# A change to a kernel

A Trainium2 kernel in Tile for eight cores. Each change is traced through the code before it is run; then its result is given, and at the end why.

## The inputs

From the reference program:

~~~python
kernel_name = 'mk_conv_preact_d2_conv_nhwc256_f8c1e7'
~~~

The reference program's inputs, by name, type and shape, before any split over the cores:

~~~text
x: bfloat16 [1, 128, 256, 256]
L0_conv_ln_w: bfloat16 [128, 256, 256]
L0_conv_ln_b: bfloat16 [128, 256, 256]
L0_conv_wq: bfloat16 [256, 128]
L0_conv_wk: bfloat16 [256, 128]
L0_conv_wv: bfloat16 [256, 128]
L0_conv_wb: bfloat16 [4, 128]
L0_conv_wg_w: bfloat16 [256, 128]
L0_conv_wg_b: bfloat16 [256]
L0_conv_wrep_w: bfloat16 [128, 256]
L0_conv_wrep_b: bfloat16 [128]
L1_conv_nonbatched_bias: bfloat16 [1, 8, 256, 256]
L1_conv_Wq: bfloat16 [256, 256]
L1_conv_Wk: bfloat16 [256, 256]
L1_conv_Wv: bfloat16 [256, 256]
L1_conv_Wg: bfloat16 [256, 256]
L1_conv_gating_bias: bfloat16 [256]
L1_conv_Wo: bfloat16 [256, 256]
L1_conv_bo: bfloat16 [256]
~~~

## The kernel

This version passes the check below. Parts that the changes do not touch are left out, as marked.

~~~python
import concourse.bass as bass
import concourse.tile as tile
from concourse import mybir
from concourse.libnrt import ArmIdentity
from concourse.masks import make_identity
from concourse.kernels.custom_comms.mesh import (
    tile_mesh_allgather_device,
    tile_mesh_alltoall_device,
)
from concourse.kernels.custom_comms.operand import get_peer_info
dt = mybir.dt
ACT = mybir.ActivationFunctionType
ALU = mybir.AluOpType
AX = mybir.AxisListType
NB_MAX = 48.0
BIAS_MAX = 30.0
REC_MAX = 1e18
REC_MIN = 1e-33
BF, FH, F32, FR = dt.bfloat16, dt.float16, dt.float32, dt.float32r
GROUPS = [list(range(8))]
CORE3 = ("core_a", "core_b", "hbm")
ROWS = 32
CH = 16
def input_shard_spec():
    return {
        "x": (None, None, CORE3, None),
        "L0_conv_ln_w": (None, CORE3, None),
        "L0_conv_ln_b": (None, CORE3, None),
    }
def kernel(tc, ins, outs):
    nc = tc.nc
    out = outs[0]
    PE, DVE, SC, POOL = nc.tensor, nc.vector, nc.scalar, nc.gpsimd
    stage = nc.dram_tensor("gather_stage", [8, CH, 256, 256], BF)
    with tc.sbuf_pool(name="const", bufs=1) as cp:
        id_b = cp.tile([128, 128], BF, name="id_b")
        id_h = cp.tile([128, 128], FH, name="id_h")
        ones_b = cp.tile([128, 128], BF, name="ones_b")
        ones_n = cp.tile([128, 128], BF, name="ones_n")
        POOL.memset(ones_n[:], 2.0**-18)
        DVE.memset(ones_b[:], 1.0)
        make_identity(nc, id_b[:])
        make_identity(nc, id_h[:])
        shift = cp.tile([128, 1], F32, name="shift")
        DVE.memset(shift[:], -20.0)
        shift1 = cp.tile([128, 1], F32, name="shift1")
        DVE.memset(shift1[:], 20.0)
        w1 = {n: cp.tile([128, 2, 256], BF, name="w1_" + n) for n in ("q", "k", "v", "g", "o")}
        nbT = cp.tile([128, 8, 2, 256], BF, name="nbT")
        gb1 = cp.tile([128, 2], F32, name="gb1")
        bo1 = cp.tile([128, 2], F32, name="bo1")
        bn2 = cp.tile([128, 2, 8, 6], F32, name="bn2")
        recs = cp.tile([128, 2 * ROWS, 4], F32, name="recs")
        lw = cp.tile([128, ROWS, 256], BF, name="lw", tag="A")
        raw1 = cp.tile([128, 13, 2, 256], BF, name="raw1")
        gbr = cp.tile([128, 4], BF, name="gbr")
        blk = cp.tile([128, 128], F32, name="blk")
# ... lines 58 to 63 left out
        Mp = [cp.tile([128, 2, 4, 32], BF, name=f"Mp{a}") for a in range(4)]
        for m in Mp:
            POOL.memset(m[:], 0.0)
        dummy = cp.tile([128, 2], F32, name="dummy")
        rmax = cp.tile([128, 2], F32, name="rmax")
        nbmax = cp.tile([128, 9], F32, name="nbmax")
        doubts = cp.tile([128, 4], F32, name="doubts")
        flag = cp.tile([128, 1], mybir.dt.int32, name="flag")
        ones_f = cp.tile([128, 128], F32, name="ones_f")
# ... lines 73 to 77 left out
        ):
            def bank(shape, dtype=F32, name="m"):
                return ps.tile(shape, dtype, name=name, tag="m", bufs=4)
            def pair_bank(shape, name="S"):
                return ps.tile(shape, F32, name=name, tag="S", bufs=2)
            x = lp.tile([128, ROWS, 256], BF, name="x")
            lb = lp.tile([128, ROWS, 256], BF, name="lb", tag="B")
            with tc.manual_schedule(engines={mybir.EngineType.SP}):
# ... lines 86 to 90 left out
                wqT = lp.tile([128, 256], FH, name="wqT")
                wkT = lp.tile([128, 256], FH, name="wkT")
                wgT = lp.tile([128, 256], FH, name="wgT")
                wvT = lp.tile([128, 256], FH, name="wvT")
                wbT = lp.tile([128, 4], FH, name="wbT")
                wrT = lp.tile([128, 2, 128], BF, name="wrT")
# ... lines 97 to 100 left out
                raw["wr"] = lp.tile([128, 256], BF, name="raw_wr")
                gb0 = lp.tile([128, 2], BF, name="gb0")
                gb0h = lp.tile([128, 2], F32, name="gb0h")
                rb0 = lp.tile([128, 128], BF, name="rb0")
                acc = [bank([128, 512], name=f"acc{a}") for a in range(2)]
                for t in range(16):
                    sq = wp.tile([128, 512], BF, name="sq", bufs=3)
                    xc = x[:, 2 * t : 2 * t + 2].rearrange("p r j -> p (r j)")
                    if t % 2:
                        SC.activation(sq[:], xc, ACT.Square)
                    else:
                        DVE.tensor_tensor(sq[:], xc, xc, ALU.mult)
                    PE.matmul(acc[0][:], ones_n[:], xc, start=t == 0, stop=t == 15)
                    PE.matmul(acc[1][:], ones_n[:], sq[:], start=t == 0, stop=t == 15)
                st = lp.tile([128, 64], F32, name="st")
# ... lines 116 to 122 left out
                stall = lp.tile([128, 8, 64], F32, name="stall", tag="ga")
                tile_mesh_allgather_device(tc, stall[:], st[:], "R p f -> S p R f", replica_groups=GROUPS)
                DVE.tensor_copy(lb[:, 16:24, :8], stall[:, :, :8])
                raw["wb"] = lp.tile([4, 128], BF, name="raw_wb")
# ... lines 127 to 129 left out
                for n in ("wv", "wg_w", "wq", "wk"):
                    raw[n] = lp.tile([128, 2, 128], BF, name="raw_" + n)
# ... lines 132 to 143 left out
            tot = lp.tile([128, 64], F32, name="tot")
            DVE.tensor_reduce(tot[:], stall[:].rearrange("p r f -> p f r"), AX.X, ALU.add)
            mean, ex2 = tot[:, :32], tot[:, 32:]
            var = lp.tile([128, 32], F32, name="var")
            u = lp.tile([128, 32], F32, name="u")
            ratio = lp.tile([128, 32], F32, name="ratio")
            lnv = lp.tile([128, 1], F32, name="lnv")
            ma = lp.tile([128, 32], F32, name="ma")
# ... lines 152 to 159 left out
            sd, u = u, lp.tile([128, 32], F32, name="u2")
            DVE.reciprocal(u[:], sd[:])
            DVE.scalar_tensor_tensor(ma[:], mean, -1.0, u[:], ALU.mult, ALU.mult)
            xl = lp.tile([128, ROWS * 256], FH, name="xl")
            xl3 = xl[:].rearrange("p (r j) -> p r j", j=256)
            tn = lp.tile([128, ROWS, 256], F32, name="tn", tag="V0")
            bloc = lp.tile([128, 2, 4, ROWS], FH, name="bloc")
            pbias = [bank([128, ROWS, 4], name="pbias") for _ in range(2)]
            wrp = lp.tile([128, 4, 64], BF, name="wrp")
            def centre(g):
                js = slice(8 * g, 8 * g + 8)
                if g < 16:
                    SC.activation(
                        tn[:, :, js], x[:, :, js], ACT.Identity, bias=ma[:, g : g + 1], scale=u[:, g : g + 1]
                    )
                else:
                    DVE.tensor_scalar(
                        tn[:, :, js], x[:, :, js], mean[:, g : g + 1], u[:, g : g + 1], ALU.subtract, ALU.mult
                    )
            def affine(j0, j1, op):
                js = slice(j0, j1)
                if j0 >= 160:
                    if op == 0:
                        POOL.tensor_tensor(tn[:, :, js], tn[:, :, js], lw[:, :, js], ALU.mult)
                    else:
                        for rs in (slice(16, 32), slice(0, 16)):
                            POOL.tensor_tensor(xl3[:, rs, js], tn[:, rs, js], lb[:, rs, js], ALU.add)
                elif op == 0:
                    DVE.tensor_tensor(xl3[:, :, js], tn[:, :, js], lw[:, :, js], ALU.mult)
                else:
                    for rs in (slice(16, 32), slice(0, 16)):
                        DVE.tensor_tensor(xl3[:, rs, js], xl3[:, rs, js], lb[:, rs, js], ALU.add)
            def warm_up(j0):
                for t in range(4):
                    wb = bank([128, 512], name="warm1")
                    PE.matmul(wb[:], id_h[:], xl3[:, 8 * t : 8 * t + 8, j0 : j0 + 64], start=True, stop=True)
            def weights():
                for n, dst, sc in (("wq", wqT, 0.125), ("wk", wkT, 1.0), ("wv", wvT, 1.0), ("wg_w", wgT, 1.0)):
                    pt = bank([128, 256], BF)
                    for t in range(2):
                        PE.transpose(pt[:, t * 128 : t * 128 + 128], raw[n][:, t], id_b[:])
                    SC.activation(dst[:], pt[:], ACT.Copy, scale=sc)
            def weights_out():
                DVE.tensor_scalar(gb0h[:], gb0[:], 0.5, None, ALU.mult)
                DVE.tensor_copy(wrp[:], raw["wr"][:].rearrange("o (c h) -> o h c", h=4))
                pt = bank([128, 2, 128], BF)
                for t in range(2):
                    PE.transpose(pt[:, t], wrp[:, 2 * t : 2 * t + 2].rearrange("o h c -> o (h c)"), id_b[:])
                DVE.tensor_copy(wrT[:], pt[:])
            def pair_bias(jt):
                for r in range(ROWS):
                    k0 = 256 * r + 128 * jt
                    PE.matmul(pbias[jt][:, r], xl[:, k0 : k0 + 128], wbT[:], start=True, stop=True)
                DVE.tensor_copy(bloc[:, jt], pbias[jt][:].rearrange("p r h -> p h r"))
            def values(r, how):
                n = 2 if how == "two" else 1
                if n == 2:
                    pv = pair_bank([128, 2, 2, 256], name="pv")[:]
                else:
                    pv = bank([128, 1, 2, 256], name="pv1")[:]
                for q in range(n):
                    for jt in range(2):
                        k0 = 256 * (r + q) + 128 * jt
                        PE.matmul(pv[:, q, jt], xl[:, k0 : k0 + 128], wvT[:], start=True, stop=True)
                dst = vx[:, r : r + n, :, :, :64].rearrange("p q t h c -> p (q t) h c")
                src = pv.rearrange("p q t (h c) -> p (q t) h c", h=4)
                if how == "dve":
                    DVE.tensor_copy(dst, src)
                else:
                    SC.copy(dst, src)
            EVERY = {
                mybir.EngineType.PE, mybir.EngineType.Activation, mybir.EngineType.DVE, mybir.EngineType.Pool,
            }
            with tc.manual_schedule(engines=EVERY):
                for g in range(26):
                    centre(g + 20 if g < 6 else g - 6)
                for g in range(26, 32):
                    centre(g)
# ... lines 238 to 247 left out
                affine(128, 160, 1)
                SC.activation(dummy[:], u[:, :2], ACT.Exp, scale=0.0)
                pt = bank([128, 4], BF)
                PE.transpose(pt[:], raw["wb"][:], id_b[:4, :4])
                SC.copy(wbT[:], pt[:])
                weights()
                warm_up(0)
                pair_bias(0)
                pair_bias(1)
                vx = lp.tile([128, ROWS, 2, 4, 65], FH, name="vx", tag="V0")
                POOL.memset(vx[:, :, :, :, 64:65], 2.0)
                ball = lp.tile([128, 8, 256], FH, name="ball", tag="ga")
# ... lines 260 to 262 left out
            def prepare(k):
                if k < 5:
                    pt = bank([128, 2, 2, 128], BF)
                    for jt in range(2):
                        for t in range(2):
                            PE.transpose(pt[:, jt, t], raw1[:, 8 + k, t, 128 * jt : 128 * jt + 128], id_b[:])
                    SC.copy(w1["qkvgo"[k]][:], pt[:].rearrange("p j t e -> p j (t e)"))
                elif k < 13:
                    h = k - 5
# ... lines 272 to 277 left out
                    if h % 4:
                        SC.activation(nbT[:, h], pt[:], ACT.Exp)
                    else:
                        SC.copy(nbT[:, h], pt[:])
            top = lp.tile([128, 2], F32, name="top")
            DVE.tensor_reduce(
                top[:, 1:2], bloc[:].rearrange("p t h r -> p (t h r)"), AX.X, ALU.max, apply_absolute_value=True
            )
            DVE.tensor_scalar(doubts[:, 1:2], top[:, 1:2], BIAS_MAX, None, ALU.is_gt)
            DVE.tensor_scalar(gb1[:], gbr[:, :2], 0.5, None, ALU.mult)
            DVE.tensor_copy(bo1[:], gbr[:, 2:])
            biasT = lp.tile([128, 2, 256], FH, name="biasT")
            biasE = lp.tile([128, 4, 2, 256], BF, name="biasE")
            def expand(h):
                src = ball[:].rearrange("p R (t h r) -> p h t R r", t=2, h=4)[:, h]
                if h == 0:
                    DVE.tensor_copy(biasT[:].rearrange("p t (R r) -> p t R r", R=8), src)
                else:
                    SC.activation(biasE[:, h].rearrange("p t (R r) -> p t R r", R=8), src, ACT.Exp)
            x1 = cp.tile([128, 2, 8, 2, CH, 16], FH, name="x1", tag="A")
            N0 = 2 * ROWS
            qs, ks, gts, Ps, os_, ogs = {}, {}, {}, {}, {}, {}
            qk = lp.tile([128, 2, 2, 2, 512], FR, name="qk", tag="B")
            Xs = []
            def swap(h):
                if h == 0:
                    Xs.append(cp.tile([128, 2, 8, 2, CH, 16], FH, name="X", tag="X"))
                X = Xs[0]
                tile_mesh_alltoall_device(
                    tc,
                    X[:, h].rearrange("p s j c i -> p s (j c i)"),
                    x1[:, h].rearrange("p s j c i -> p s (j c i)"),
                    replica_groups=GROUPS,
                )
            def gate(rr, g):
                if g == 0:
                    gts[rr] = wp.tile([128, 2, 512], FH, name="gT", bufs=6)
                pg = bank([128, 512], name="pg")
                PE.matmul(
                    pg[:], wgT[:, 128 * g : 128 * g + 128], xl[:, 512 * rr : 512 * rr + 512], start=True, stop=True
                )
                SC.activation(gts[rr][:, g], pg[:], ACT.Tanh, bias=gb0h[:, g : g + 1], scale=0.5)
            def project(rr, part):
                if part == 0:
# ... lines 322 to 329 left out
                if part % 2:
                    SC.copy(dst[:, g], pq[:])
                else:
                    DVE.tensor_copy(dst[:, g], pq[:])
            def scores(u):
                r, g = u // 2, u % 2
                qT, kT, c0 = qs[r // 2], ks[r // 2], 256 * (r % 2)
                S = pair_bank([128, 2, 2, 256])
                if g == 0:
                    PE.matmul(S[:, 0], id_h[:], biasT[:], start=True, stop=False)
                for kt in range(2):
                    for b in range(2):
                        pp = slice(64 * b, 64 * b + 64)
                        PE.matmul(
                            S[:, b, kt],
                            kT[pp, g, c0 + 128 * kt : c0 + 128 * kt + 128],
                            qT[pp, g, c0 : c0 + 256],
                            start=b + g > 0,
                            stop=b + g > 0 or kt == 1,
                        )
                Ps[u] = wp.tile([128, 2, 2, 256], BF, name="P", bufs=4)
                SC.activation(Ps[u][:], S[:], ACT.Exp, bias=shift[:])
            def scale(u):
                POOL.tensor_tensor(Ps[u][:, 1], Ps[u][:, 1], biasE[:, 2 * (u % 2) + 1], ALU.mult)
                if u % 2 == 1:
                    DVE.tensor_tensor(Ps[u][:, 0], Ps[u][:, 0], biasE[:, 2], ALU.mult)
            def average(u):
                r, g = u // 2, u % 2
                P = Ps.pop(u)
                if g == 0:
                    os_[r] = wp.tile([128, 2, 4, 64], FH, name="o")
                O = bank([128, 2, 2, 65], name="O")
                for qt in range(2):
                    for b in range(2):
                        for kt in range(2):
                            PE.matmul(
                                O[:, qt, b],
                                P[:, b, kt, 128 * qt : 128 * qt + 128],
                                vx[:, r, kt, 2 * g + b],
                                start=kt == 0,
                                stop=kt == 1,
                            )
                rec = recs[:, u].rearrange("p (t b) -> p t b", t=2)
                DVE.reciprocal(rec, O[:, :, :, 64])
                return O
            def divide(u, O):
                r, g = u // 2, u % 2
                rec = recs[:, u].rearrange("p (t b) -> p t b", t=2)
                DVE.tensor_tensor(
                    os_[r][:, :, 2 * g : 2 * g + 2],
                    O[:, :, :, :64],
                    rec.unsqueeze(3).to_broadcast([128, 2, 2, 64]),
                    ALU.mult,
                )
            def turn(r):
                o = os_.pop(r)
                oT = bank([128, 2, 256], FH, name="oT")
                for g in range(2):
                    for qt in range(2):
                        PE.transpose(
                            oT[:, g, 128 * qt : 128 * qt + 128],
                            o[:, qt, 2 * g : 2 * g + 2].rearrange("p h c -> p (h c)"),
                            id_h[:],
                        )
                ogs[r] = wp.tile([128, 2, 256], FH, name="og")
# ... lines 395 to 397 left out
            def finish_row(r):
                og = ogs.pop(r)
                y = bank([128, 2, 128], name="y")
                for jt in range(2):
                    js = slice(128 * jt, 128 * jt + 128)
                    PE.matmul(y[:, jt], og[:, 0, js], wrT[:, 0], start=True, stop=False)
                    PE.matmul(y[:, jt], og[:, 1, js], wrT[:, 1], start=False, stop=False)
                    PE.matmul(y[:, jt], x[:, r, js], id_b[:], start=False, stop=True)
                DVE.tensor_tensor(
                    x1[:, r // 16, :, :, :, r % 16].rearrange("p s t c -> p t s c"),
# ... lines 408 to 414 left out
            ALL = {
                mybir.EngineType.PE, mybir.EngineType.Activation, mybir.EngineType.DVE, mybir.EngineType.Pool,
            }
            with tc.manual_schedule(engines=ALL):
# ... lines 419 to 428 left out
                    gate(0, g)
                values(8, "two")
                for r in (10, 11):
                    values(r, "dve")
                for g in range(2):
                    gate(1, g)
                expand(0)
                scores(0)
                expand(1)
                scale(0)
                expand(3)
                expand(2)
                for u in range(N0 + 4):
                    if u + 1 < N0:
                        scores(u + 1)
                    if 0 <= u - 1 < N0:
                        O = average(u - 1)
                    if u // 4 + 1 < ROWS // 2:
# ... lines 447 to 477 left out
        ):
            def bank(shape, dtype=F32, name="m"):
                return ps.tile(shape, dtype, name=name, tag="m", bufs=4)
            mvx = lp.tile([128, 5], F32, name="mvx")
            mv = mvx[:, :4].rearrange("p (a b) -> p a b", a=2)
            DVE.tensor_reduce(mvx[:, 4:5], doubts[:, 1:4], AX.X, ALU.add)
            tmp = lp.tile([128, 2], F32, name="tmp")
# ... lines 485 to 488 left out
            mva = lp.tile([128, 8, 5], F32, name="mva")
# ... lines 490 to 493 left out
            X = Xs[0]
            ms = lp.tile([128, 5], F32, name="ms")
# ... lines 496 to 498 left out
            gs = lp.tile([128, 2, 2], F32, name="gs")
            DVE.tensor_copy(gs[:], pst[:])
            rj = lp.tile([128, 2], F32, name="rj")
# ... lines 502 to 507 left out
            SC.activation(rj[:], rj[:], ACT.Sqrt)
            SC.activation(dummy[:], rj[:], ACT.Exp, scale=0.0)
            sd, rj = rj, lp.tile([128, 2], F32, name="rj2")
            DVE.reciprocal(rj[:], sd[:])
            V = lp.tile([128, CH, 2, 8, 33], FH, name="V")
            POOL.memset(V[:, :, :, :, 32:33], 2.0)
            xn = lp.tile([128, 2, CH, 256], FH, name="xn")
            def normalise(c0, c1):
                for jt in range(2):
                    for h in range(2):
                        DVE.tensor_scalar(
                            xn[:, jt, c0:c1].rearrange("p c (s h i) -> p h s c i", s=8, h=2)[:, h],
                            X[:, h, :, jt, c0:c1],
                            gs[:, jt, 0:1],
                            rj[:, jt : jt + 1],
                            ALU.subtract,
                            ALU.mult,
                        )
            widen = lp.tile([128, 2, 128], FH, name="widen")
            offset = lp.tile([128, 2, 128], F32, name="offset")
            row = lp.tile([128, 256], F32, name="row")
            def residual():
                for jt in range(2):
                    POOL.tensor_scalar(widen[:, jt], id_h[:], sd[:, jt : jt + 1], None, ALU.mult)
                    POOL.tensor_scalar(
                        offset[:, jt], ones_f[:], gs[:, jt, 0:1], bo1[:, jt : jt + 1], ALU.mult, ALU.add
                    )
                    POOL.tensor_tensor(ident[:, jt], ones_f[:], id_h[:], ALU.mult)
            def residual_row():
                pr = bank([128, 256], name="pr")
                for jt in range(2):
                    PE.matmul(
                        pr[:, 128 * jt : 128 * jt + 128], offset[:, jt], ident[:, jt], start=True, stop=True
                    )
                SC.copy(row[:], pr[:])
            ident = lp.tile([128, 2, 128], F32, name="ident")
            with tc.collective(replica_groups=GROUPS, shared_outs=[stage[:]], sems=8, alternate_barrier_sems=True) as cc:
# ... lines 545 to 563 left out
                def arms():
                    for arm in tc.SwitchCoreId([mybir.EngineType.Pool], n=128):
                        rank = arm.logical % 8
                        yield arm, rank, arm.logical - rank
                def send(c, ot):
                    for arm, rank, base in arms():
                        if c == 0:
                            cc.wait_entry_barrier(synchronizes=[stage[:]])
                        if rank:
# ... lines 573 to 580 left out
                            )
                        else:
                            nc.gpsimd.dma_start(out[0, c].rearrange("(t p) j -> p t j", p=128), ot[:])
                def collect(b):
# ... lines 585 to 597 left out
                N1 = 4 * CH
                qs, ks, gs_, Mss, Ps, Os, os_, ogs, recs1 = {}, {}, {}, {}, {}, {}, {}, {}, {}
                def where(n):
                    return n // 4, (n // 2) % 2, n % 2
                def project(c2, part):
                    if part == 0:
                        qs[c2] = wp.tile([128, 2, 2, 256], FR, name="qT1", bufs=3)
                        ks[c2] = wp.tile([128, 2, 2, 256], FR, name="kT1", bufs=3)
                        gs_[c2] = wp.tile([128, 2, 2, 256], FH, name="gT1", bufs=3)
                    if part < 6:
# ... lines 608 to 619 left out
                        if n == "q":
                            SC.activation(d, pq[:], ACT.Copy, scale=32.0**-0.5)
                        elif n == "k":
                            SC.copy(d, pq[:])
                        else:
                            SC.activation(d, pq[:], ACT.Tanh, bias=gb1[:, e : e + 1], scale=0.5)
                    else:
                        c = 2 * c2 + part - 6
                        pv = bank([128, 2, 256], name="pv")
                        for it in range(2):
                            for jt in range(2):
# ... lines 631 to 636 left out
                                )
                        SC.copy(V[:, c, :, :, :32], pv[:].rearrange("p t (h d) -> p t h d", h=8))
                def scores(n1, n2):
                    two = n2 is not None and 0 <= n2 < N1
                    one = n1 is not None and n1 < N1
                    S1, S2 = [None] * 2, [None] * 2
                    if two:
                        c, g, hp = where(n2)
                        for b in range(2):
                            S2[b] = ps.tile([128, 2, 256], F32, name="S2", tag="S2", bufs=2)
                            if b + hp == 0:
                                PE.matmul(S2[b][:], id_b[:], nbT[:, 4 * g + 2 * hp + b], start=True, stop=False)
                        Ms = Mss[n2 // 2]
                        for b in range(2):
                            pp = slice(32 * (2 * hp + b), 32 * (2 * hp + b) + 32)
                            PE.matmul(
                                S2[b][:],
                                ones_b[pp, :],
                                Ms[pp].unsqueeze(1).to_broadcast([32, 2, 256]),
                                start=b + hp > 0,
                                stop=False,
                                tile_position=(32 * (2 * hp + b), 0),
                            )
                    if one:
                        for b in range(2):
                            S1[b] = ps.tile([128, 2, 256], F32, name="S1", tag="S1", bufs=2)
                    for t in range(2):
# ... lines 664 to 675 left out
                        if two:
                            c, g, hp = where(n2)
                            for b in range(2):
                                pp = slice(32 * (2 * hp + b), 32 * (2 * hp + b) + 32)
                                PE.matmul(
                                    S2[b][:, t],
                                    ks[c // 2][pp, g, c % 2, 128 * t : 128 * t + 128],
                                    qs[c // 2][pp, g, c % 2],
                                    start=False,
                                    stop=t == 1,
                                    tile_position=(32 * (2 * hp + b), 0),
                                )
                    if two:
                        P = Ps[n2] = wp.tile([128, 2, 2, 256], BF, name="P1", bufs=5)
                        SC.activation(P[:, 1], S2[1][:], ACT.Exp, bias=shift1[:])
                        POOL.tensor_tensor(P[:, 1], P[:, 1], nbT[:, 4 * g + 2 * hp + 1], ALU.mult)
                        if hp:
                            SC.activation(P[:, 0], S2[0][:], ACT.Exp, bias=shift1[:])
                        else:
                            SC.activation(P[:, 0], S2[0][:], ACT.Exp)
                    if one:
                        c, g, hp = where(n1)
                        m = Mp[(n1 // 2) % 4]
                        for b in range(2):
                            DVE.tensor_reduce(m[:, :, 2 * hp + b, 0], S1[b][:], AX.X, ALU.max, negate=True)
                def scale(n):
                    c, g, hp = where(n)
                    if hp:
                        POOL.tensor_tensor(Ps[n][:, 0], Ps[n][:, 0], nbT[:, 4 * g + 2], ALU.mult)
                def turn_max(G):
                    MT = bank([128, 256], BF, name="MT")
                    m = Mp[G % 4]
                    for qt in range(2):
                        PE.transpose(
                            MT[:, 128 * qt : 128 * qt + 128], m[:, qt].rearrange("p h e -> p (h e)"), id_b[:]
                        )
                    Mss[G] = wp.tile([128, 256], BF, name="Ms")
                    SC.copy(Mss[G][:], MT[:])
                def average(n):
                    c, g, hp = where(n)
                    P = Ps.pop(n)
                    if g == 0 and hp == 0:
                        os_[c] = wp.tile([128, 2, 256], FH, name="o1")
                    if hp == 0:
                        Os[n // 2] = bank([128, 2, 4, 33], name="O")
                    O = Os[n // 2]
                    for qt in range(2):
                        for b in range(2):
                            for kt in range(2):
                                PE.matmul(
                                    O[:, qt, 2 * hp + b],
                                    P[:, b, kt, 128 * qt : 128 * qt + 128],
                                    V[:, c, kt, 4 * g + 2 * hp + b],
                                    start=kt == 0,
                                    stop=kt == 1,
                                )
                    if hp == 1:
                        rec = wp.tile([128, 2, 4], F32, name="rec1")
                        DVE.reciprocal(rec[:], O[:, :, :, 32])
                        recs1[n // 2] = rec
                def divide(n):
                    c, g, hp = where(n)
                    if hp == 1:
                        O, rec = Os.pop(n // 2), recs1.pop(n // 2)
                        DVE.tensor_tensor(
                            os_[c][:, :, 128 * g : 128 * g + 128].rearrange("p t (h d) -> p t h d", h=4),
                            O[:, :, :, :32],
                            rec[:].unsqueeze(3).to_broadcast([128, 2, 4, 32]),
                            ALU.mult,
                        )
                def turn(c):
                    o = os_.pop(c)
                    oT = bank([128, 2, 256], FH, name="oT")
                    for g in range(2):
                        for qt in range(2):
                            PE.transpose(
                                oT[:, g, 128 * qt : 128 * qt + 128], o[:, qt, 128 * g : 128 * g + 128], id_h[:]
                            )
                    ogs[c] = wp.tile([128, 2, 256], FH, name="og1")
                    DVE.scalar_tensor_tensor(ogs[c][:], gs_[c // 2][:, :, c % 2], 1.0, oT[:], ALU.add, ALU.mult)
                def finish_channel(c):
                    og = ogs.pop(c)
                    ot = wp.tile([128, 2, 256], BF, name="ot", bufs=3)
                    y = bank([128, 2, 256], name="y")
                    for it in range(2):
                        isl = slice(128 * it, 128 * it + 128)
                        PE.matmul(y[:, it], og[:, 0, isl], w1["o"][:, 0], start=True, stop=False)
                        PE.matmul(y[:, it], og[:, 1, isl], w1["o"][:, 1], start=False, stop=False)
                        for jt in range(2):
                            PE.matmul(
                                y[:, it, 128 * jt : 128 * jt + 128],
                                xn[:, jt, c, isl],
                                widen[:, jt],
                                start=False,
                                stop=jt == 1,
                            )
# ... lines 772 to 814 left out
def exact(tc, ins, out):
    nc = tc.nc
    PE, DVE, SC, POOL = nc.tensor, nc.vector, nc.scalar, nc.gpsimd
    stage = nc.dram_tensor("gather_exact", [8, 8, 128, 1024], BF)
    with tc.sbuf_pool(name="x_const", bufs=1) as cp:
        id_b = cp.tile([128, 128], BF, name="id_b")
        id_h = cp.tile([128, 128], FH, name="id_h")
        ones_b = cp.tile([128, 128], BF, name="ones_b")
        make_identity(nc, id_b[:])
        make_identity(nc, id_h[:])
        DVE.memset(ones_b[:], 1.0)
        w1 = {n: cp.tile([128, 2, 256], BF, name="w1_" + n) for n in ("q", "k", "v", "g", "o")}
        Mp = [cp.tile([128, 2, 4, 32], BF, name=f"Mp{a}") for a in range(4)]
        for m in Mp:
            POOL.memset(m[:], 0.0)
        gb1 = cp.tile([128, 2], F32, name="gb1")
        bo1 = cp.tile([128, 256], BF, name="bo1")
        x1 = cp.tile([128, 8, 2, CH, ROWS], FH, name="x1")
        bn2 = cp.tile([128, 2, 8, 6], F32, name="bn2")
# ... lines 834 to 837 left out
        ):
            def bank(shape, dtype=F32, name="m"):
                return ps.tile(shape, dtype, name=name, tag="m", bufs=4)
            def pair_bank(shape, name="S"):
                return ps.tile(shape, F32, name=name, tag="S", bufs=2)
            x = lp.tile([128, ROWS, 256], BF, name="x")
            for t in range(4):
                nc.sync.dma_start(x[:, 8 * t : 8 * t + 8], ins["x"][0, :, 8 * t : 8 * t + 8])
            wqT = lp.tile([128, 256], FR, name="wqT")
            wkT = lp.tile([128, 256], FR, name="wkT")
            wgT = lp.tile([128, 256], FR, name="wgT")
            wvT = lp.tile([128, 256], FR, name="wvT")
            wbT = lp.tile([128, 4], FR, name="wbT")
            wrT = lp.tile([128, 2, 128], BF, name="wrT")
            raw = {}
            for n in ("wq", "wk", "wv", "wg_w"):
                raw[n] = lp.tile([128, 2, 128], BF, name="raw_" + n)
                nc.scalar.dma_start(raw[n][:], ins["L0_conv_" + n][:].rearrange("(t p) c -> p t c", p=128))
            raw["wb"] = lp.tile([4, 128], BF, name="raw_wb")
            nc.scalar.dma_start(raw["wb"][:], ins["L0_conv_wb"][:, :])
            raw["wr"] = lp.tile([128, 256], BF, name="raw_wr")
            nc.scalar.dma_start(raw["wr"][:], ins["L0_conv_wrep_w"][:, :])
            gb0 = lp.tile([128, 2], BF, name="gb0")
            nc.scalar.dma_start(gb0[:], ins["L0_conv_wg_b"][:].rearrange("(t p) -> p t", p=128))
            gb0h = lp.tile([128, 2], F32, name="gb0h")
            DVE.tensor_scalar(gb0h[:], gb0[:], 0.5, None, ALU.mult)
            rb0 = lp.tile([128, 128], BF, name="rb0")
# ... lines 865 to 874 left out
            wrp = lp.tile([128, 4, 64], BF, name="wrp")
# ... lines 876 to 880 left out
            for t in range(16):
                sq = wp.tile([128, 512], BF, name="sq")
# ... lines 883 to 886 left out
            st = lp.tile([128, 64], F32, name="st")
# ... lines 888 to 894 left out
            stall = lp.tile([128, 8, 64], F32, name="stall", tag="ga")
            tile_mesh_allgather_device(tc, stall[:], st[:], "R p f -> S p R f", replica_groups=GROUPS)
            tot = lp.tile([128, 64], F32, name="tot")
# ... lines 898 to 900 left out
            var = lp.tile([128, 32], F32, name="var")
            u = lp.tile([128, 32], F32, name="u")
            ratio = lp.tile([128, 32], F32, name="ratio")
            lnv = lp.tile([128, 1], F32, name="lnv")
# ... lines 905 to 913 left out
            mj = lp.tile([128, 256], F32, name="mj")
            aj = lp.tile([128, 256], F32, name="aj")
            for dst, src in ((mj, mean), (aj, u[:])):
                DVE.tensor_copy(
                    dst[:].rearrange("p (g e) -> p g e", e=8), src.unsqueeze(2).to_broadcast([128, 32, 8])
                )
            xl = lp.tile([128, ROWS * 256], FR, name="xl")
            vx = lp.tile([128, 64, 4, 65], FH, name="vx")
            gT = lp.tile([128, 2, ROWS * 256], FH, name="gT")
            POOL.memset(vx[:, :, :, 64:65], 1.0)
            pb = pair_bank([128, 64, 4], name="pb")
            for t in range(8):
                r = slice(4 * t, 4 * t + 4)
                lw = wp.tile([128, 4, 256], BF, name="lw")
                lb = wp.tile([128, 4, 256], BF, name="lb")
                nc.sync.dma_start(lw[:], ins["L0_conv_ln_w"][:, r])
                nc.sync.dma_start(lb[:], ins["L0_conv_ln_b"][:, r])
                t1 = wp.tile([128, 4, 256], F32, name="t1")
# ... lines 932 to 942 left out
                for s in range(4):
# ... lines 944 to 947 left out
                    k = 8 * t + 2 * s
                    SC.copy(vx[:, k : k + 2, :, :64], pv[:].rearrange("p q (h c) -> p q h c", h=4))
                for s in range(2):
                    cs = slice(1024 * t + 512 * s, 1024 * t + 512 * s + 512)
                    for g in range(2):
                        pg = bank([128, 512])
                        PE.matmul(pg[:], wgT[:, 128 * g : 128 * g + 128], xl[:, cs], start=True, stop=True)
                        SC.activation(gT[:, g, cs], pg[:], ACT.Tanh, bias=gb0h[:, g : g + 1], scale=0.5)
            bloc = lp.tile([128, 2, 4, ROWS], FH, name="bloc")
            DVE.tensor_copy(
                bloc[:].rearrange("p t h r -> p r t h"), pb[:].rearrange("p (r t) h -> p r t h", t=2)
            )
            ball = lp.tile([128, 8, 256], FH, name="ball", tag="ga")
# ... lines 961 to 963 left out
            biasT = lp.tile([128, 4, 2, 256], FH, name="biasT")
            for h in range(4):
                DVE.tensor_copy(
                    biasT[:, h].rearrange("p t (R r) -> p t R r", R=8),
                    ball[:].rearrange("p R (t h r) -> p h t R r", t=2, h=4)[:, h],
                )
            biasN = lp.tile([128, 4, 2, 256], FH, name="biasN")
            for h in range(4):
                pt = bank([128, 2, 256], FH, name="bt")
                for qt in range(2):
                    for kt in range(2):
                        PE.transpose(
                            pt[:, qt, 128 * kt : 128 * kt + 128], biasT[:, h, kt, 128 * qt : 128 * qt + 128], id_h[:]
                        )
                DVE.tensor_copy(biasN[:, h], pt[:])
            for rr in range(ROWS // 2):
                qT = wp.tile([128, 2, 512], FR, name="qT")
                kT = wp.tile([128, 2, 512], FR, name="kT")
# ... lines 982 to 987 left out
                for r2 in range(2):
                    r = 2 * rr + r2
                    o = wp.tile([128, 2, 4, 64], FH, name="o")
                    m = Mp[r % 4]
                    for h in range(4):
                        pp = slice(64 * (h % 2), 64 * (h % 2) + 64)
                        S = bank([128, 2, 256], name="S1")
                        PE.matmul(S[:], id_h[:], biasN[:, h], start=True, stop=False)
                        for qt in range(2):
                            PE.matmul(
                                S[:, qt],
                                qT[pp, h // 2, 256 * r2 + 128 * qt : 256 * r2 + 128 * qt + 128],
                                kT[pp, h // 2, 256 * r2 : 256 * r2 + 256],
                                start=False,
                                stop=qt == 1,
                            )
                        DVE.tensor_reduce(m[:, :, h, 0], S[:], AX.X, ALU.max, negate=True)
                    MT = bank([128, 256], BF, name="MT")
                    for qt in range(2):
                        PE.transpose(
                            MT[:, 128 * qt : 128 * qt + 128], m[:, qt].rearrange("p h e -> p (h e)"), id_b[:]
                        )
                    Ms = wp.tile([128, 256], BF, name="Ms0")
                    SC.copy(Ms[:], MT[:])
                    for g in range(2):
                        S = pair_bank([128, 2, 2, 256])
                        for b in range(2):
                            PE.matmul(
                                S[:, b], id_h[:], biasT[:, 2 * g + b], start=True, stop=False
                            )
                        for b in range(2):
                            pp = slice(32 * (2 * g + b), 32 * (2 * g + b) + 32)
                            PE.matmul(
                                S[:, b],
                                ones_b[pp, :],
                                Ms[pp].unsqueeze(1).to_broadcast([32, 2, 256]),
                                start=False,
                                stop=False,
                                tile_position=(32 * (2 * g + b), 0),
                            )
                        for kt in range(2):
                            for b in range(2):
                                pp = slice(64 * b, 64 * b + 64)
                                PE.matmul(
                                    S[:, b, kt],
                                    kT[pp, g, 256 * r2 + 128 * kt : 256 * r2 + 128 * kt + 128],
                                    qT[pp, g, 256 * r2 : 256 * r2 + 256],
                                    start=False,
                                    stop=kt == 1,
                                )
                        P = wp.tile([128, 2, 2, 256], BF, name="P", bufs=3)
                        SC.activation(P[:], S[:], ACT.Exp)
                        O = bank([128, 2, 2, 65])
                        for qt in range(2):
# ... lines 1042 to 1050 left out
                        den = wp.tile([128, 2, 2], F32, name="den")
                        rec = wp.tile([128, 2, 2], F32, name="rec")
# ... lines 1053 to 1061 left out
                    for g in range(2):
                        for qt in range(2):
                            PE.transpose(
                                oT[:, g, 128 * qt : 128 * qt + 128],
                                o[:, qt, 2 * g : 2 * g + 2].rearrange("p h c -> p (h c)"),
                                id_h[:],
                            )
                    og = wp.tile([128, 2, 256], FH, name="og")
# ... lines 1070 to 1073 left out
                    for jt in range(2):
                        js = slice(128 * jt, 128 * jt + 128)
                        PE.matmul(y[:, jt], og[:, 0, js], wrT[:, 0], start=True, stop=False)
                        PE.matmul(y[:, jt], og[:, 1, js], wrT[:, 1], start=False, stop=False)
                        PE.matmul(y[:, jt], x[:, r, js], id_b[:], start=False, stop=True)
                    for jt in range(2):
                        DVE.tensor_tensor(x1[:, :, jt, :, r], y[:, jt].rearrange("p (s c) -> p s c", s=8),
# ... lines 1081 to 1091 left out
        ):
            def bank(shape, dtype=F32, name="m"):
                return ps.tile(shape, dtype, name=name, tag="m", bufs=4)
            def pair_bank(shape, name="S"):
                return ps.tile(shape, F32, name=name, tag="S", bufs=2)
            nbT = lp.tile([128, 8, 2, 256], BF, name="nbT")
            nbN = lp.tile([128, 8, 2, 256], BF, name="nbN")
            for n, key in (("q", "Wq"), ("k", "Wk"), ("v", "Wv"), ("g", "Wg"), ("o", "Wo")):
                rw = wp.tile([128, 2, 256], BF, name="rw")
# ... lines 1101 to 1116 left out
            gbr = lp.tile([128, 2], BF, name="gbr")
# ... lines 1118 to 1120 left out
            blk = lp.tile([128, 128], F32, name="blk")
# ... lines 1122 to 1127 left out
            mv = lp.tile([128, 2, 2], F32, name="mv")
            tmp = lp.tile([128, 2], F32, name="tmp")
# ... lines 1130 to 1133 left out
            mva = lp.tile([128, 8, 4], F32, name="mva")
# ... lines 1135 to 1137 left out
            X = lp.tile([128, 8, 2, CH, ROWS], FH, name="X")
# ... lines 1139 to 1144 left out
            ms = lp.tile([128, 4], F32, name="ms")
# ... lines 1146 to 1148 left out
            gs = lp.tile([128, 2, 2], F32, name="gs")
            DVE.tensor_copy(gs[:], pst[:])
            rj = lp.tile([128, 2], F32, name="rj")
# ... lines 1152 to 1156 left out
            xn = lp.tile([128, 2, CH, 256], FH, name="xn")
# ... lines 1158 to 1167 left out
            Xr = lp.tile([128, 2, CH, 256], FH, name="Xr")
# ... lines 1169 to 1171 left out
            V = lp.tile([128, CH, 2, 8, 33], FH, name="V")
            POOL.memset(V[:, :, :, :, 32:33], 1.0)
            with tc.collective(replica_groups=GROUPS, shared_outs=[stage[:]], sems=8, alternate_barrier_sems=True) as cc:
                pas = {a.logical: a.pa for a in (ArmIdentity(k, n=128) for k in range(128))}
                def exchange(q, ot):
                    for arm in tc.SwitchCoreId([mybir.EngineType.Pool, mybir.EngineType.SP], n=128):
                        rank = arm.logical % 8
                        base = arm.logical - rank
                        if rank:
                            if q < 8:
# ... lines 1182 to 1189 left out
                                )
                        else:
                            if q == 0:
                                cc.wait_entry_barrier(synchronizes=[stage[:]])
# ... lines 1194 to 1209 left out
                for c2 in range(CH // 2):
                    qT = wp.tile([128, 2, 2, 256], FH, name="qT1")
                    kT = wp.tile([128, 2, 2, 256], FH, name="kT1")
                    gT1 = wp.tile([128, 2, 2, 256], FH, name="gT1")
                    for n, dst in (("q", qT), ("k", kT), ("g", gT1)):
                        for e in range(2):
# ... lines 1216 to 1227 left out
                            elif n == "k":
                                SC.copy(d, pq[:])
                            else:
                                SC.activation(d, pq[:], ACT.Tanh, bias=gb1[:, e : e + 1], scale=0.5)
                    ot = wp.tile([128, 2, 2, 256], BF, name="ot")
                    for cc2 in range(2):
                        c = 2 * c2 + cc2
                        pv = bank([128, 2, 256])
                        for it in range(2):
                            for jt in range(2):
# ... lines 1238 to 1243 left out
                                )
                        SC.copy(V[:, c, :, :, :32], pv[:].rearrange("p t (h d) -> p t h d", h=8))
                        o = wp.tile([128, 2, 256], FH, name="o1")
                        for g in range(2):
                            m = Mp[(2 * c + g) % 4]
                            for hp in range(2):
                                S = pair_bank([128, 2, 2, 256])
                                for b in range(2):
                                    PE.matmul(S[:, b], id_b[:], nbN[:, 4 * g + 2 * hp + b], start=True, stop=False)
                                for qt in range(2):
                                    for b in range(2):
                                        pp = slice(32 * (2 * hp + b), 32 * (2 * hp + b) + 32)
                                        PE.matmul(
                                            S[:, b, qt],
                                            qT[pp, g, cc2, 128 * qt : 128 * qt + 128],
                                            kT[pp, g, cc2],
                                            start=False,
                                            stop=qt == 1,
                                            tile_position=(32 * (2 * hp + b), 0),
# ... lines 1263 to 1270 left out
                            MT = bank([128, 256], BF, name="MT")
                            for qt in range(2):
                                PE.transpose(
                                    MT[:, 128 * qt : 128 * qt + 128],
                                    m[:, qt].rearrange("p h e -> p (h e)"),
                                    id_b[:],
                                )
                            Ms = wp.tile([128, 256], BF, name="Ms")
                            SC.copy(Ms[:], MT[:])
                            O = bank([128, 2, 4, 33], name="O")
                            for hp in range(2):
                                S = pair_bank([128, 2, 2, 256])
                                for b in range(2):
                                    PE.matmul(S[:, b], id_b[:], nbT[:, 4 * g + 2 * hp + b], start=True, stop=False)
                                for b in range(2):
                                    pp = slice(32 * (2 * hp + b), 32 * (2 * hp + b) + 32)
# ... lines 1287 to 1303 left out
                                P = wp.tile([128, 2, 2, 256], BF, name="P1", bufs=3)
# ... lines 1305 to 1315 left out
                            den = wp.tile([128, 2, 4], F32, name="den1")
                            rec = wp.tile([128, 2, 4], F32, name="rec1")
# ... lines 1318 to 1331 left out
                        og = wp.tile([128, 2, 256], FH, name="og1")
# ... lines 1333 to 1352 left out
~~~

## The check

Each version is built for the chip and then run in the instruction-level simulator with its race detector on. The run must end, and the outputs must be finite and agree with the reference within bounds. A version can fail by a data race, a semaphore race, a deadlock, NaN or inf, wrong values, a read of memory that it has not written, or a refusal by the build. The simulator fills memory that was never written with NaN and refuses most reads of bytes that still belong to an earlier tile. Tile gives a tile its slot at its first write; tiles of one tag take their slots in the order in which the code first writes them, while other ready work may be reordered; a deadlock over slots is found when the kernel is built.

## Change 1, to the kernel above

~~~diff
--- before.py
+++ after.py
@@ -43,8 +43,6 @@
         make_identity(nc, id_h[:])
         shift = cp.tile([128, 1], F32, name="shift")
         DVE.memset(shift[:], -20.0)
-        shift1 = cp.tile([128, 1], F32, name="shift1")
-        DVE.memset(shift1[:], 20.0)
         w1 = {n: cp.tile([128, 2, 256], BF, name="w1_" + n) for n in ("q", "k", "v", "g", "o")}
         nbT = cp.tile([128, 8, 2, 256], BF, name="nbT")
         gb1 = cp.tile([128, 2], F32, name="gb1")
@@ -286,14 +284,12 @@
             DVE.tensor_scalar(doubts[:, 1:2], top[:, 1:2], BIAS_MAX, None, ALU.is_gt)
             DVE.tensor_scalar(gb1[:], gbr[:, :2], 0.5, None, ALU.mult)
             DVE.tensor_copy(bo1[:], gbr[:, 2:])
-            biasT = lp.tile([128, 2, 256], FH, name="biasT")
             biasE = lp.tile([128, 4, 2, 256], BF, name="biasE")
             def expand(h):
                 src = ball[:].rearrange("p R (t h r) -> p h t R r", t=2, h=4)[:, h]
-                if h == 0:
-                    DVE.tensor_copy(biasT[:].rearrange("p t (R r) -> p t R r", R=8), src)
-                else:
-                    SC.activation(biasE[:, h].rearrange("p t (R r) -> p t R r", R=8), src, ACT.Exp)
+                SC.activation(
+                    biasE[:, h].rearrange("p t (R r) -> p t R r", R=8), src, ACT.Exp, bias=shift[:]
+                )
             x1 = cp.tile([128, 2, 8, 2, CH, 16], FH, name="x1", tag="A")
             N0 = 2 * ROWS
             qs, ks, gts, Ps, os_, ogs = {}, {}, {}, {}, {}, {}
@@ -335,8 +331,6 @@
                 r, g = u // 2, u % 2
                 qT, kT, c0 = qs[r // 2], ks[r // 2], 256 * (r % 2)
                 S = pair_bank([128, 2, 2, 256])
-                if g == 0:
-                    PE.matmul(S[:, 0], id_h[:], biasT[:], start=True, stop=False)
                 for kt in range(2):
                     for b in range(2):
                         pp = slice(64 * b, 64 * b + 64)
@@ -344,15 +338,14 @@
                             S[:, b, kt],
                             kT[pp, g, c0 + 128 * kt : c0 + 128 * kt + 128],
                             qT[pp, g, c0 : c0 + 256],
-                            start=b + g > 0,
-                            stop=b + g > 0 or kt == 1,
+                            start=True,
+                            stop=True,
                         )
                 Ps[u] = wp.tile([128, 2, 2, 256], BF, name="P", bufs=4)
-                SC.activation(Ps[u][:], S[:], ACT.Exp, bias=shift[:])
+                SC.activation(Ps[u][:], S[:], ACT.Exp)
             def scale(u):
                 POOL.tensor_tensor(Ps[u][:, 1], Ps[u][:, 1], biasE[:, 2 * (u % 2) + 1], ALU.mult)
-                if u % 2 == 1:
-                    DVE.tensor_tensor(Ps[u][:, 0], Ps[u][:, 0], biasE[:, 2], ALU.mult)
+                DVE.tensor_tensor(Ps[u][:, 0], Ps[u][:, 0], biasE[:, 2 * (u % 2)], ALU.mult)
             def average(u):
                 r, g = u // 2, u % 2
                 P = Ps.pop(u)
@@ -432,12 +425,12 @@
                     values(r, "dve")
                 for g in range(2):
                     gate(1, g)
-                expand(0)
                 scores(0)
-                expand(1)
+                for h in (1, 0):
+                    expand(h)
                 scale(0)
-                expand(3)
-                expand(2)
+                for h in (3, 2):
+                    expand(h)
                 for u in range(N0 + 4):
                     if u + 1 < N0:
                         scores(u + 1)
@@ -687,12 +680,9 @@
                                 )
                     if two:
                         P = Ps[n2] = wp.tile([128, 2, 2, 256], BF, name="P1", bufs=5)
-                        SC.activation(P[:, 1], S2[1][:], ACT.Exp, bias=shift1[:])
+                        SC.activation(P[:, 1], S2[1][:], ACT.Exp)
                         POOL.tensor_tensor(P[:, 1], P[:, 1], nbT[:, 4 * g + 2 * hp + 1], ALU.mult)
-                        if hp:
-                            SC.activation(P[:, 0], S2[0][:], ACT.Exp, bias=shift1[:])
-                        else:
-                            SC.activation(P[:, 0], S2[0][:], ACT.Exp)
+                        SC.activation(P[:, 0], S2[0][:], ACT.Exp)
                     if one:
                         c, g, hp = where(n1)
                         m = Mp[(n1 // 2) % 4]
@@ -710,7 +700,7 @@
                             MT[:, 128 * qt : 128 * qt + 128], m[:, qt].rearrange("p h e -> p (h e)"), id_b[:]
                         )
                     Mss[G] = wp.tile([128, 256], BF, name="Ms")
-                    SC.copy(Mss[G][:], MT[:])
+                    SC.activation(Mss[G][:], MT[:], ACT.Copy, bias=20.0)
                 def average(n):
                     c, g, hp = where(n)
                     P = Ps.pop(n)
~~~

### Trace

1. Hunks in order.
 - (a) `shift1` ([128,1] F32, value 20) and its memset leave pool `const`.
 - (b) `biasT` leaves `lp`. `expand(h)` now always writes `biasE[:, h]` as Exp with `bias=shift[:]`.
 - (c) First-stage `scores` loses the `id_h`/`biasT` matmul into bank `S[:, 0]`.
 - (d) All first-stage score matmuls become `start=True, stop=True`, and the Exp into `Ps[u]` loses its shift.
 - (e) `scale(u)` multiplies `Ps[u][:, 0]` on DVE for every u, using `biasE[:, 2 * (u % 2)]`.
 - (f) The expand calls are reordered: after `scores(0)`, heads 1, 0, then `scale(0)`, then heads 3, 2.
 - (g) Second-stage `scores` loses `bias=shift1[:]` on the Exps of `S2`.
 - (h) `turn_max` replaces `SC.copy(Mss[G][:], MT[:])` with `SC.activation(Mss[G][:], MT[:], ACT.Copy, bias=20.0)`.

2. Hunks (a) and (b), names. Is a removed name still read? The printed readers of `shift1` were the two Exps in (g), and `biasT` was written in `expand` and read in `scores`; all are edited. `exact` makes its own `biasT`. `shift` is written by `DVE.memset(shift[:], -20.0)` at the top and is a [128,1] F32 SBUF operand, a legal per-partition bias. Space only shrinks: 2*256*2 = 1024 bytes per partition for `biasT` and a few for `shift1`.

3. Hunks (c) and (d), PSUM flags. `S` is [128,2,2,256] F32, 4096 bytes, two banks; `S[:, b]` is one 2 KiB bank. For u=0, trip kt=0,b=0 writes columns 0..255 of bank 0, kt=0,b=1 writes columns 0..255 of bank 1, then kt=1 writes columns 256..511 of each. Does the kt=1 `start=True` destroy the kt=0 half? The Trainium skill's PSUM page says `first_mm` clears bits over the bank and not data, and no later matmul accumulates onto the kt=0 half. Each 256-column block is one complete product with a contraction of 64 partitions. The same form already served g=1 and b=1. The data stands for u=0, u=63 and between.

4. Row-tile question on (d): b=0 uses partitions 0..63 and b=1 uses 64..127, so they are different row tiles. They write different banks, `S[:, 0]` and `S[:, 1]`, so two row tiles do not meet in one bank. Within a bank, kt=0 and kt=1 use the same row tile.

5. Hunks (e) and (f), order and coverage. `scale(0)` reads `biasE[:, 1]` and `biasE[:, 0]`, and both expands stand before it in program order. For u=1, `scale(1)` reads heads 3 and 2, written by the loop `for h in (3, 2)` ahead of the `for u` loop. For u=63 it is heads 3 and 2 again, written long before. Is anything unwritten? The slices of h = 0..3 cover all four slots of `biasE`. Tile derives the waits between Activation, DVE and Pool from these accesses.

6. First-stage values. Previously P was exp(s + bias - 20) for head 0, and exp(s - 20) times exp(bias) for the others. Now it is exp(s) * exp(bias - 20) for all heads, the same product. Head 2 on DVE and heads 1, 3 on Pool keep their algebra. exp(s) stays finite in bf16 unless s passes about 88; exp(-20) is about 2e-9, well inside bf16 range. The denominators keep their size, so `recs` is in its earlier range. The added DVE multiply on [128,2,256] bf16 SBUF operands is legal and partition-aligned.

7. Hunks (g) and (h), intended algebra. The intent is to move +20 out of the Exp and into the max row `Ms`, which a matmul adds to `S2`. Is the operand form legal? ACTIVATE takes scale and bias as immediates, PSUM input is allowed, and the output is bf16 SBUF. The bias is added to every element of the [128,256] tile `MT`, which leads to the question of how many rows of `Ms` feed one score.

8. Contents of `MT`. `Mp` tiles are [128, 2, 4, 32], zeroed by `POOL.memset(m[:], 0.0)`. The only write in the second stage is `DVE.tensor_reduce(m[:, :, 2 * hp + b, 0], ..., negate=True)`, at e=0. `turn_max` transposes `m[:, qt].rearrange("p h e -> p (h e)")`, so row 32*h of `MT` holds -max for head h, and rows 32*h+1 .. 32*h+31 hold 0. Before the change `Ms` kept those 31 zeros. After it, row 32*h holds -max + 20 and each of the other 31 rows holds 20.

9. Reading `Ms`. `pp = slice(32 * (2 * hp + b), 32 * (2 * hp + b) + 32)`, and the matmul is `ones_b[pp, :]` as stationary operand against `Ms[pp]` broadcast to [32, 2, 256]. `ones_b` is all 1.0, and lhsT.T @ rhs contracts over the 32 partitions. For hp=0,b=0, rows 0..31: sum = (-max + 20) + 31*20 = -max + 640. For hp=1,b=1, rows 96..127: the same sum. Every group G = 0 .. 31 has it, so no trip escapes. The old sum was -max + 31*0.

10. Effect. `S2` becomes s - max + 640 (plus nb for b+hp=0). At the key that attains the maximum, s - max is near 0 up to the rounding of a bf16 max, so the argument is about 640. fp32 Exp overflows above about 88.7; the Trainium skill gives exp special handling of large inputs, and no finite fp32 or bf16 value can hold e^640. Only keys more than about 550 below the maximum would stay finite. `P` therefore holds inf.

11. Downstream. `O` sums inf times V, including the 2.0 column, giving inf denominators; V entries of both signs give inf - inf. `DVE.reciprocal` yields 0 and `divide` forms inf * 0 = NaN, which passes through `turn` to the output matmul. Could a fallback hide it? The printed `doubts` use the first stage's bias maximum, with lines left out for others; the bad P appears on the way in any case.

12. Weighing. The space, names, PSUM flags and orderings close. The 32-fold addition of 20 is certain on every schedule and for the first group already; nothing earlier in the build or run is shown to fail. The forecast is inf, then NaN, in the second stage's probabilities.

Verdict before the run: it produces NaN or inf (chance of passing: 4 in 100).

### Result

The version produced NaN or inf.

~~~text
concourse.bass_interp.WorkerFailure: Worker process crashed during simulation: 1 (exit code 1), 2 (exit code 1), 3 (exit code 1), 4 (exit code 1), 5 (exit code 1), 6 (exit code 1), 7 (exit code 1), 8 (exit code 1)
Worker 1 raised bass_rust.NonfiniteError: dt.float32@S2_3010_set:[[512, 128], [1, 512]]_acted has 65535 nonfinite elements, 99.99847412109375%
(The other workers' errors are in this exception's `raised`, and on stderr.)
~~~

## Trying a fix

Steps 8 to 10 found it: the `bias=20.0` in `turn_max` is summed over 32 rows into 640. Worker 1's float32 `S2_3010_set`, [512, 128], `_acted`, is that Exp's result: 65535 of 65536 elements are nonfinite. This repair supplies 20 in total, so 0.625 per row.

~~~diff
--- before.py
+++ after.py
@@ -701,5 +701,5 @@
                         )
                     Mss[G] = wp.tile([128, 256], BF, name="Ms")
-                    SC.activation(Mss[G][:], MT[:], ACT.Copy, bias=20.0)
+                    SC.activation(Mss[G][:], MT[:], ACT.Copy, bias=20.0 / 32)
                 def average(n):
                     c, g, hp = where(n)
~~~

Every head's 32 rows now sum to -max + 20, and 0.625 is exact in bf16. Rounding -max + 0.625 shifts all keys of a query alike, so it cancels in the division. The heads with nb inside their scores newly gain the 20; with nb up to 48 the exponent is about 68, still finite. The first stage ran without a reported nonfinite. Its extra bf16 rounding on head 0 is the remaining risk for the bounds, a small one. Chance of passing: 91 in 100.

The patched version passed the check.

The run confirms that 20 in total per score passes the check; the patched version was not run on a chip. The message's pattern is [[512, 128], [1, 512]] in pairs of step and count: 128 partitions of 512 elements each, not a shape of [512, 128]. The patch cures the fault and gives up nothing of the change. The forecast's exponent of "about 68" is a guess at left-out lines: it takes nb to stay within 48 and the maximum to leave nb out. The first-stage hunks passed only together with the rest, so none is proven alone.

## Why change 1 failed

The deciding rule is that a matmul computes lhsT.T @ rhs and so sums over every partition it is given, zero padding included; it comes from the Trainium skill and the code. In the passing kernel `SC.copy(Mss[G][:], MT[:])` kept the zeros, and the 20 entered once, in Exp, through `shift1`, for every head but those with nb in their scores, which had no 20. A chip would be harmed too: the same arithmetic overflows the probabilities there and spoils the output (not run).

The trace in hindsight. The forecast was right. Steps 8 and 9 decided it, and step 10 placed the failure at Exp, where the message puts it. The result does not test the later NaN path of step 11, since the run stopped earlier; its remark on `doubts` rested partly on left-out lines. The patched version keeps the hunks closed in steps 2 to 6, so in the simulator they pass together.

To carry over. When a constant moves from an Exp bias into a row that a ones matmul spreads, count the partitions the matmul sums: a constant added to all 32 rows, zero padding included, arrives 32 times.
